# A change to a kernel

A Trainium2 kernel in Tile for eight cores. Each change is traced through the code before it is run; then its result is given, and at the end why.

## The inputs

From the reference program:

~~~python
kernel_name = 'mk_xattn_seq_d1_seqx_r4_0fcf36'
~~~

The reference program's inputs, by name, type and shape, before any split over the cores:

~~~text
x: bfloat16 [16, 256, 512]
ctx_2048: bfloat16 [16, 256, 512]
L0_xattn_Wq: bfloat16 [256, 256]
L0_xattn_Wk: bfloat16 [256, 256]
L0_xattn_Wv: bfloat16 [256, 256]
L0_xattn_Wo: bfloat16 [256, 256]
L0_xattn_ln_q_g: bfloat16 [256]
L0_xattn_ln_q_b: bfloat16 [256]
L0_xattn_ln_kv_g: bfloat16 [256]
L0_xattn_ln_kv_b: bfloat16 [256]
L0_xattn_ffn_ln_g: bfloat16 [256]
L0_xattn_ffn_ln_b: bfloat16 [256]
L0_xattn_W1: bfloat16 [256, 512]
L0_xattn_b1: bfloat16 [512]
L0_xattn_W2: bfloat16 [512, 256]
L0_xattn_b2: bfloat16 [256]
~~~

## The kernel

This version passes the check below. Lines that stand in the diff are not repeated here, as marked.

~~~python
import math
import numpy as np
import ml_dtypes
import concourse.bass as bass
import concourse.tile as tile
from concourse import mybir
from concourse.libnrt import get_dma_mask_from_physical, logical_to_physical_core_id
BF = mybir.dt.bfloat16
F32 = mybir.dt.float32
I32 = mybir.dt.int32
ALU = mybir.AluOpType
ACT = mybir.ActivationFunctionType
AX = mybir.AxisListType
ET = mybir.EngineType
C, T, H, DH, NB = 256, 512, 16, 16, 2
EPS = 1e-5
SAFE_QK2 = 57600.0
def input_shard_spec():
    ax = ("core_a", "core_b", "hbm")
    return {"x": (ax, None, None), "ctx_2048": (ax, None, None)}
def _consts():
    pos = np.arange(T, dtype=np.float64)[:, None]
    div = np.exp(np.arange(0, C, 2, dtype=np.float64) * (-math.log(10000.0) / C))
    ang = pos * div
    pe = np.zeros((T, C))
    pe[:, 0::2] = np.sin(ang)
    pe[:, 1::2] = np.cos(ang)
    pe = pe.T.reshape(2, 128, T).transpose(1, 0, 2).reshape(128, 2 * T)
    ident = np.eye(128)
    mean = np.full((128, 128), 1.0 / C)
    ones = np.ones((128, 128))
# ... lines 32 to 76 stand in the diff
        w1 = cst.tile([128, 2, 2 * C], BF, name="w1")
        w2 = cst.tile([128, 4, C], BF, name="w2")
        nc.sync.dma_start(out=wo[:], in_=W["Wo"].rearrange("(k p) c -> p k c", p=128))
# ... lines 80 to 385 stand in the diff
                me = int(arm) % 128
                if rank:
                    cc.remote_dma(
                        land[i][:, rank, :], ob[i][:].rearrange("p k t -> p (k t)"), remote_sem=cc.sems[i],
                        pid=to % 8, routing_id=arm.pa.rid, dma_engine_mask=get_dma_mask_from_physical(me, to),
                    )
                else:
                    cc.wait_entry_barrier(synchronizes=[land[i][:]])
                    tot = 0
                    for r in range(1, 8):
# ... lines 396 to 423 stand in the diff
~~~

## The check

Each version is built for the chip and then run in the instruction-level simulator with its race detector on. The run must end, and the outputs must be finite and agree with the reference within bounds. A version can fail by a data race, a semaphore race, a deadlock, NaN or inf, wrong values, a read of memory that it has not written, or a refusal by the build. The simulator fills memory that was never written with NaN and refuses most reads of bytes that still belong to an earlier tile. Tile gives a tile its slot at its first write; tiles of one tag take their slots in the order in which the code first writes them, while other ready work may be reordered; a deadlock over slots is found when the kernel is built. The race detector takes semaphore waits and drains, with what follows from them, as order. Queue order serves between TensorE's matmuls and transposes, except in the row-tile case below; on another engine it does not order a compute instruction's write after an earlier compute instruction's read, whatever the distance. It also counts as data races, when nothing orders them, two engines on one PSUM bank and 32-partition quadrant, reads included; two matmuls from different row tiles of one tiling mode into one bank and quadrant; and two Pool instructions in which different Q7 cores both read or both write the same 16 partitions, the cores being counted from each operand's start partition. A wait on an engine's compute instruction covers its earlier compute instructions. Most reads of SBUF or PSUM bytes last written under another tensor's name are refused, padding included.

## Change 1, to the kernel above

~~~diff
--- before.py
+++ after.py
@@ -32,45 +32,60 @@
     blk = np.zeros((128, 8))
     blk[np.arange(128), np.arange(128) // 16] = 1.0
     small = np.concatenate([ident, mean, ones, blk], axis=1)
-    return pe.astype(ml_dtypes.bfloat16), small.astype(ml_dtypes.bfloat16)
+    return pe.astype(ml_dtypes.bfloat16), small.astype(ml_dtypes.bfloat16), blk.astype(np.float32)
 def kernel(tc: tile.TileContext, ins: dict, outs: list) -> None:
     nc = tc.nc
     W = {k.replace("L0_xattn_", ""): v for k, v in ins.items()}
     x_d, c_d, out_d = ins["x"], ins["ctx_2048"], outs[0]
-    pe_np, small_np = _consts()
+    pe_np, small_np, mask_np = _consts()
     pe_d, small_d = nc.inline_tensor(pe_np, name="pe_tab"), nc.inline_tensor(small_np, name="small_tab")
+    mask_d = nc.inline_tensor(mask_np, name="mask_tab")
     from contextlib import ExitStack
     with ExitStack() as es:
         pool = lambda name, bufs, **k: es.enter_context(tc.tile_pool(name=name, bufs=bufs, **k))
         cst = pool("cst", 1)
         wk = pool("wk", 2)
-        pp = pool("pp", 8)
+        pp = pool("pp", 10)
         psS = pool("psS", 3, space=bass.MemoryType.PSUM)
         psV = pool("psV", 1, space=bass.MemoryType.PSUM)
         psM = pool("psM", 1, space=bass.MemoryType.PSUM)
-        land = [cst.tile([128, 8, 2 * n], BF, name=f"land{i}") for i, n in enumerate((T, T // 2, T // 2))]
+        pieces = [(0, 0, T), (1, 0, 384), (1, 384, 128)]
+        land = [cst.tile([128, 8, 2 * n], BF, name=f"land{i}") for i, (_, _, n) in enumerate(pieces)]
         cc = es.enter_context(
             tc.collective(replica_groups=[list(range(8))], shared_outs=[l[:] for l in land], sems=3)
         )
-        xr, cr = [], []
-        for b in range(NB):
-            xr.append(cst.tile([128, 2, T], BF, name=f"xr{b}"))
-            cr.append(cst.tile([128, 2, T], BF, name=f"cr{b}"))
+        es.enter_context(tc.manual_schedule(engines={ET.Activation}))
+        mm = nc.tensor.matmul
+        V, G, A = nc.vector, nc.gpsimd, nc.scalar
+        xr = [cst.tile([128, 2, T], BF, name=f"xr{b}") for b in range(NB)]
+        cr = [cst.tile([128, 2, T], BF, name=f"cr{b}") for b in range(NB)]
         pe = cst.tile([128, 2, T], BF, name="pe")
         small = cst.tile([128, 392], BF, name="small")
+        mask = cst.tile([128, 8], F32, name="mask")
+        wqkv = cst.tile([128, 2, 3, C], BF, name="wqkv")
+        vec = {}
         view = lambda d, b: d[b].rearrange("(k p) t -> p k t", p=128)
-        nc.sync.dma_start(out=cr[0][:], in_=view(c_d, 0))
-        nc.sync.dma_start(out=pe[:], in_=pe_d[:].rearrange("p (k t) -> p k t", k=2))
-        nc.sync.dma_start(out=xr[0][:], in_=view(x_d, 0))
-        nc.scalar.dma_start(out=small[:], in_=small_d[:])
-        wqkv = cst.tile([128, 2, 3, C], BF, name="wqkv")
-        for i, n in ((1, "Wk"), (0, "Wq"), (2, "Wv")):
-            nc.scalar.dma_start(out=wqkv[:, :, i, :], in_=W[n].rearrange("(k p) c -> p k c", p=128))
-        vec = {}
-        for n in ("ln_kv_g", "ln_q_g", "ln_q_b", "ln_kv_b", "ffn_ln_g", "ffn_ln_b", "b1", "b2"):
+        ldw = lambda eng, i, n: eng.dma_start(out=wqkv[:, :, i, :], in_=W[n].rearrange("(k p) c -> p k c", p=128))
+        def ldv(n):
             k = 4 if n == "b1" else 2
             vec[n] = cst.tile([128, k], BF, name="v_" + n)
-            nc.gpsimd.dma_start(out=vec[n][:], in_=W[n].rearrange("(k p) -> p k", p=128))
+            G.dma_start(out=vec[n][:], in_=W[n].rearrange("(k p) -> p k", p=128))
+        nc.sync.dma_start(out=xr[0][:], in_=view(x_d, 0))
+        A.dma_start(out=pe[:], in_=pe_d[:].rearrange("p (k t) -> p k t", k=2))
+        nc.sync.dma_start(out=cr[0][:], in_=view(c_d, 0))
+        A.dma_start(out=small[:], in_=small_d[:])
+        ldw(nc.sync, 0, "Wq")
+        ldw(A, 1, "Wk")
+        for n in ("ln_q_g", "ln_kv_g", "ln_q_b"):
+            ldv(n)
+        ldw(nc.sync, 2, "Wv")
+        G.dma_start(out=mask[:], in_=mask_d[:])
+        dum = cst.tile([128, 4], F32, name="dum")
+        neghalf = cst.tile([128, 4], F32, name="neghalf")
+        V.memset(neghalf[:], -0.5)
+        A.activation(dum[:], neghalf[:], ACT.Exp)
+        for n in ("ln_kv_b", "ffn_ln_g", "ffn_ln_b", "b1", "b2"):
+            ldv(n)
         nc.sync.dma_start(out=cr[1][:], in_=view(c_d, 1))
         nc.sync.dma_start(out=xr[1][:], in_=view(x_d, 1))
         wo = cst.tile([128, 2, C], BF, name="wo")
@@ -80,306 +95,367 @@
         nc.sync.dma_start(out=w1[:], in_=W["W1"].rearrange("(k p) c -> p k c", p=128))
         nc.sync.dma_start(out=w2[:], in_=W["W2"].rearrange("(k p) c -> p k c", p=128))
         ident, meanm, ones, blk = (small[:, 0:128], small[:, 128:256], small[:, 256:384], small[:, 384:392])
-        neghalf = cst.tile([128, 4], F32, name="neghalf")
-        nc.gpsimd.memset(neghalf[:], -0.5)
-        QT = [cst.tile([128, 4, T], BF, name=f"QT{b}") for b in range(NB)]
-        KT = [cst.tile([128, 4, T], BF, name=f"KT{b}") for b in range(NB)]
+        QM = [cst.tile([128, H, T], BF, name=f"QM{b}") for b in range(NB)]
+        KA = [[cst.tile([128, T], BF, name=f"KA{b}{e}") for e in range(2)] for b in range(NB)]
+        KB = [[cst.tile([128, T], BF, name=f"KB{b}{e}") for e in range(2)] for b in range(NB)]
         VA = [cst.tile([128, 4, H, 17], BF, name=f"VA{b}") for b in range(NB)]
         for b in range(NB):
-            nc.gpsimd.memset(KT[b][:], 1.0)
-            nc.gpsimd.memset(QT[b][:], 0.0)
-            nc.gpsimd.memset(VA[b][:], 1.0)
-        mm = nc.tensor.matmul
+            for e in range(2):
+                G.memset(KB[b][e][:], 1.0)
+            G.memset(VA[b][:], 1.0)
         def misc(shape, dt=F32, big=False):
             if big:
                 return psS.tile(shape, dt, name="S")
             return psM.tile(shape, dt, name="M")
         wc = cst.tile([128, 2, 3, C], BF, name="wc")
         w1c = cst.tile([128, 2, 2 * C], BF, name="w1c")
-        bias = cst.tile([128, 8], F32, name="bias")
+        bq = cst.tile([128, 2], F32, name="bq")
         b1f = cst.tile([128, 4], F32, name="b1f")
         b2f = cst.tile([128, 2], F32, name="b2f")
         gf = cst.tile([128, 2], F32, name="gf")
         bqf = cst.tile([128, 2], F32, name="bqf")
         bvc = cst.tile([128, 2], BF, name="bvc")
-        def centre(dst, src, g, n, big):
+        def centre(dst, src, g, n, ps):
             wg = wk.tile([128, 2, n], BF, name="wg", tag=f"wg{n}")
             for k in range(2):
-                nc.vector.tensor_scalar(wg[:, k, :], src[:, k], g[:, k : k + 1], None, ALU.mult)
-            ps = misc([128, n], big=big)
-            for k in range(2):
-                mm(ps[:], meanm, wg[:, k, :], start=k == 0, stop=k == 1)
-            for k in range(2):
-                nc.vector.tensor_tensor(dst[:, k], wg[:, k, :], ps[:], ALU.subtract)
-        def prep_qkv():
-            for i, g in ((1, "ln_kv_g"), (0, "ln_q_g"), (2, "ln_kv_g")):
-                centre(wc[:, :, i, :], wqkv[:, :, i, :], vec[g], C, True)
-            ps = misc([128, 2, 2], big=True)
-            for hh in range(2):
+                V.tensor_scalar(wg[:, k, :], src[:, k], g[:, k : k + 1], None, ALU.mult)
+            for k in range(2):
+                mm(ps, meanm, wg[:, k, :], start=k == 0, stop=k == 1)
+            for k in range(2):
+                V.tensor_tensor(dst[:, k], wg[:, k, :], ps, ALU.subtract)
+        def matvec(ps, w, v, n):
+            for m in range(n):
                 for k in range(2):
-                    mm(ps[:, 0, hh : hh + 1], wqkv[:, k, 0, hh * 128 : hh * 128 + 128], vec["ln_q_b"][:, k : k + 1],
-                       start=k == 0, stop=k == 1)
-            nc.vector.tensor_copy(bias[:, 0:2], ps[:, 0, :])
+                    mm(ps[:, m : m + 1], w[:, k, m * 128 : m * 128 + 128], v[:, k : k + 1], start=k == 0, stop=k == 1)
         def prep_rest():
-            centre(w1c, w1, vec["ffn_ln_g"], 2 * C, False)
+            ps = misc([128, T])
+            centre(w1c, w1, vec["ffn_ln_g"], 2 * C, ps[:])
             yield
             ps = misc([128, 8])
-            for hh in range(2):
-                for k in range(2):
-                    mm(ps[:, hh : hh + 1], wqkv[:, k, 2, hh * 128 : hh * 128 + 128], vec["ln_kv_b"][:, k : k + 1],
-                       start=k == 0, stop=k == 1)
-            for m in range(4):
-                for k in range(2):
-                    mm(ps[:, 2 + m : 3 + m], w1[:, k, m * 128 : m * 128 + 128], vec["ffn_ln_b"][:, k : k + 1],
-                       start=k == 0, stop=k == 1)
-            nc.vector.tensor_copy(bvc[:], ps[:, 0:2])
-            nc.vector.tensor_tensor(b1f[:], ps[:, 2:6], vec["b1"][:], ALU.add)
-            nc.vector.tensor_copy(b2f[:], vec["b2"][:])
+            matvec(ps[:, 0:2], wqkv[:, :, 2, :], vec["ln_kv_b"], 2)
+            matvec(ps[:, 2:6], w1, vec["ffn_ln_b"], 4)
+            V.tensor_copy(bvc[:], ps[:, 0:2])
+            V.tensor_tensor(b1f[:], ps[:, 2:6], vec["b1"][:], ALU.add)
+            V.tensor_copy(b2f[:], vec["b2"][:])
             yield
             ps = misc([128, 2])
-            for hh in range(2):
-                for k in range(2):
-                    mm(ps[:, hh : hh + 1], wo[:, k, hh * 128 : hh * 128 + 128], bvc[:, k : k + 1], start=k == 0, stop=k == 1)
-            nc.vector.tensor_copy(gf[:], vec["ln_q_g"][:])
-            nc.vector.tensor_tensor(bqf[:], ps[:], vec["ln_q_b"][:], ALU.add)
-            yield
-        def stats(xp, n, big, sq_eng):
-            sq = wk.tile([128, 2, T], BF, name="sq")
-            if sq_eng == "act":
-                nc.scalar.activation(sq[:, :, :n], xp, ACT.Square)
-            elif sq_eng == "dve":
-                nc.vector.tensor_tensor(sq[:, :, :n], xp, xp, ALU.mult)
-            else:
-                nc.gpsimd.tensor_tensor(sq[:, :, :n], xp, xp, ALU.mult)
-            nt = n // 128
-            ps = misc([128, 2, 4], big=big)
+            matvec(ps, wo, bvc, 2)
+            V.tensor_copy(gf[:], vec["ln_q_g"][:])
+            V.tensor_tensor(bqf[:], ps[:], vec["ln_q_b"][:], ALU.add)
+            yield
+        def stat_mm(ps, xp, sq, n):
             for i, src in enumerate((xp, sq)):
-                for t in range(nt):
+                for t in range(n // 128):
                     for k in range(2):
                         mm(ps[:, i, t : t + 1], src[:, k, t * 128 : t * 128 + 128], meanm[:, 0:1], start=k == 0, stop=k == 1)
-            st = wk.tile([128, 2, 4], F32, name="st")
-            nc.vector.tensor_copy(st[:, :, :nt], ps[:, :, :nt])
+        def rstd(ps, n):
+            nt = n // 128
+            st = wk.tile([128, 2, 4], F32, name="st", bufs=4)
+            V.tensor_copy(st[:, :, :nt], ps[:, :, :nt])
             nm2 = wk.tile([128, 4], F32, name="nm2")
-            nc.vector.scalar_tensor_tensor(nm2[:, :nt], st[:, 0, :nt], -1.0, st[:, 0, :nt], ALU.mult, ALU.mult)
+            V.scalar_tensor_tensor(nm2[:, :nt], st[:, 0, :nt], -1.0, st[:, 0, :nt], ALU.mult, ALU.mult)
             ve = wk.tile([128, 4], F32, name="ve")
-            nc.vector.scalar_tensor_tensor(ve[:, :nt], st[:, 1, :nt], EPS, nm2[:, :nt], ALU.add, ALU.add)
+            V.scalar_tensor_tensor(ve[:, :nt], st[:, 1, :nt], EPS, nm2[:, :nt], ALU.add, ALU.add)
             rs = wk.tile([128, 4], F32, name="rs", bufs=4)
-            nc.gpsimd.tensor_tensor(rs[:, :nt], ve[:, :nt], neghalf[:, :nt], ALU.pow)
+            G.tensor_tensor(rs[:, :nt], ve[:, :nt], neghalf[:, :nt], ALU.pow)
             return st, rs
         def bcast(ps, col, n):
             dg = wk.tile([128, T], BF, name="dg")
             for t in range(n // 128):
-                nc.vector.tensor_scalar(dg[:, t * 128 : t * 128 + 128], ident, col[:, t : t + 1], None, ALU.mult)
+                V.tensor_scalar(dg[:, t * 128 : t * 128 + 128], ident, col[:, t : t + 1], None, ALU.mult)
             mm(ps, ones, dg[:, :n], start=True, stop=True)
-        qn = [cst.tile([128, 2, T], BF, name=f"qn{b}") for b in range(NB)]
-        flag = [cst.tile([1, 1], I32, name=f"flag{b}") for b in range(NB)]
-        sqq = [cst.tile([128, 2, 2, T], BF, name=f"sqq{b}") for b in range(NB)]
-        def repack(dst, src):
-            for g in range(4):
-                lo = 64 * (g % 2)
-                for j in range(4):
-                    nc.sync.dma_start(
-                        out=dst[32 * j : 32 * j + 16, g, :],
-                        in_=src[lo + 16 * j : lo + 16 * j + 16, g // 2, :],
-                    )
-        def pre(b, big):
-            eng = "act" if big else "pool"
-            v = nc.vector if big else nc.gpsimd
-            cp = wk.tile([128, 2, T], BF, name="cp")
-            xp = wk.tile([128, 2, T], BF, name="xp")
-            v.tensor_tensor(cp[:], cr[b][:], pe[:], ALU.add)
-            v.tensor_tensor(xp[:], xr[b][:], pe[:], ALU.add)
-            st, rs = stats(cp, T, big, eng)
-            yield
-            ps = misc([128, T], big=big)
-            bcast(ps[:], rs, T)
-            bck = wk.tile([128, T], BF, name="bck")
-            nc.vector.tensor_copy(bck[:], ps[:])
-            yield
-            kc = wk.tile([128, 2, T], BF, name="kc")
-            for hh in range(2):
-                ps = misc([128, T], big=big)
-                for k in range(2):
-                    mm(ps[:], wc[:, k, 1, hh * 128 : hh * 128 + 128], cp[:, k, :], start=k == 0, stop=k == 1)
-                nc.vector.tensor_tensor(kc[:, hh, :], ps[:], bck[:], ALU.mult)
-                yield
-            repack(KT[b], kc)
-            st, rsx = stats(xp, T, big, eng)
-            yield
-            mr = wk.tile([128, 4], F32, name="mr")
-            nc.vector.tensor_tensor(mr[:], st[:, 0, :], rsx[:], ALU.mult)
-            bcx = wk.tile([128, 2, T], BF, name="bcx")
-            for i, col in enumerate((rsx, mr)):
-                ps = misc([128, T], big=big)
-                bcast(ps[:], col, T)
-                nc.vector.tensor_copy(bcx[:, i, :], ps[:])
-                yield
-            qc = wk.tile([128, 2, T], BF, name="qc")
-            for hh in range(2):
-                ps = misc([128, T], big=big)
-                for k in range(2):
-                    mm(ps[:], wc[:, k, 0, hh * 128 : hh * 128 + 128], xp[:, k, :], start=k == 0, stop=k == 1)
-                qt = wk.tile([128, T], BF, name="qt")
-                nc.vector.tensor_tensor(qt[:], ps[:], bcx[:, 0, :], ALU.mult)
-                nc.vector.tensor_scalar(qc[:, hh, :], qt[:], bias[:, hh : hh + 1], None, ALU.add)
-                yield
-            repack(QT[b], qc)
+        def proj(ps, i, e, src):
+            for k in range(2):
+                mm(ps, wc[:, k, i, e * 128 : e * 128 + 128], src[:, k, :], start=k == 0, stop=k == 1)
+        rq = [cst.tile([128, 2, T], BF, name=f"rq{b}") for b in range(NB)]
+        bcs = [cst.tile([128, 3, T], BF, name=f"bcs{b}") for b in range(NB)]
+        qcs = [cst.tile([128, 2, T], BF, name=f"qc{b}") for b in range(NB)]
+        cp = [cst.tile([128, 2, T], BF, name=f"cp{b}") for b in range(NB)]
+        xp = [cst.tile([128, 2, T], BF, name=f"xp{b}") for b in range(NB)]
+        prod = cst.tile([1, 2], F32, name="prod")
+        flag = cst.tile([1, 1], I32, name="flag")
+        def k_done(b, e):
+            G.tensor_copy(KB[b][e][64:128, :], KA[b][e][64:128, :])
+        def q_heads(b, e, qt, hs):
+            for j in hs:
+                V.tensor_scalar(QM[b][:, 8 * e + j, :], qt, bq[:, e : e + 1], mask[:, j : j + 1], ALU.add, ALU.mult)
+        def q_done(b, e, qt):
+            V.tensor_scalar(qcs[b][:, e, :], qt, bq[:, e : e + 1], None, ALU.add)
+        def job_k(b, e):
+            ps = misc([128, T])
+            proj(ps[:], 1, e, cp[b])
+            V.tensor_tensor(KA[b][e][:], ps[:], bcs[b][:, 0, :], ALU.mult)
+            k_done(b, e)
+            yield
+        def job_q(b, e):
+            ps = misc([128, T])
+            proj(ps[:], 0, e, xp[b])
+            qt = wk.tile([128, T], BF, name="qt")
+            V.tensor_tensor(qt[:], ps[:], bcs[b][:, 1, :], ALU.mult)
+            q_heads(b, e, qt[:], range(4))
+            yield
+            q_heads(b, e, qt[:], range(4, 8))
+            q_done(b, e, qt[:])
+            yield
+        def job_v(b, rs):
             for tt in range(2):
-                ps = misc([128, 2, C], big=big)
+                ps = misc([128, 2, C])
                 for t in range(2):
                     kt = tt * 2 + t
                     for k in range(2):
-                        mm(ps[:, t, :], cp[:, k, kt * 128 : kt * 128 + 128], wc[:, k, 2, :], start=k == 0, stop=k == 1)
+                        mm(ps[:, t, :], cp[b][:, k, kt * 128 : kt * 128 + 128], wc[:, k, 2, :], start=k == 0, stop=k == 1)
                 for t in range(2):
                     kt = tt * 2 + t
-                    nc.vector.tensor_scalar(
+                    V.tensor_scalar(
                         VA[b][:, kt, :, 0:16], ps[:, t, :].rearrange("p (h d) -> p h d", h=H), rs[:, kt : kt + 1], None, ALU.mult
                     )
                 yield
-            for k in range(2):
-                v.tensor_tensor(qn[b][:, k, :], xp[:, k, :], bcx[:, 0, :], ALU.mult)
-                v.tensor_tensor(qn[b][:, k, :], qn[b][:, k, :], bcx[:, 1, :], ALU.subtract)
-            nc.gpsimd.tensor_tensor(sqq[b][:, 0], qc[:], qc[:], ALU.mult)
-            nc.gpsimd.tensor_tensor(sqq[b][:, 1], kc[:], kc[:], ALU.mult)
-            ps = misc([128, 2, 4, 2, 8], big=big)
+        def job_mr(b, st, rsx):
+            mr = wk.tile([128, 4], F32, name="mr")
+            V.tensor_tensor(mr[:], st[:, 0, :], rsx[:], ALU.mult)
+            ps = misc([128, T])
+            bcast(ps[:], mr, T)
+            V.tensor_copy(bcs[b][:, 2, :], ps[:])
+            yield
+        def job_res(b):
+            for k in range(2):
+                G.tensor_tensor(rq[b][:, k, :], xp[b][:, k, :], bcs[b][:, 1, :], ALU.mult)
+                G.tensor_tensor(rq[b][:, k, :], rq[b][:, k, :], bcs[b][:, 2, :], ALU.subtract)
+                V.tensor_scalar(rq[b][:, k, :], rq[b][:, k, :], gf[:, k : k + 1], bqf[:, k : k + 1], ALU.mult, ALU.add)
+            yield
+        def job_check(b):
+            sqq = wk.tile([128, 2, 2, T], BF, name="sqq", bufs=1)
+            G.tensor_tensor(sqq[:, 0], qcs[b][:], qcs[b][:], ALU.mult)
+            for e in range(2):
+                G.tensor_tensor(sqq[:, 1, e], KA[b][e][:], KA[b][e][:], ALU.mult)
+            yield
+            ps = misc([128, 2, 4, 2, 8])
             for i in range(2):
                 for t in range(4):
-                    for hh in range(2):
-                        mm(ps[:, i, t, hh, :], sqq[b][:, i, hh, t * 128 : t * 128 + 128], blk, start=True, stop=True)
+                    for e in range(2):
+                        mm(ps[:, i, t, e, :], sqq[:, i, e, t * 128 : t * 128 + 128], blk, start=True, stop=True)
             mx = wk.tile([128, 2], BF, name="mx")
-            nc.vector.tensor_reduce(mx[:], ps[:].rearrange("p i t h e -> p i (t h e)"), AX.X, ALU.max)
-            yield
-            ps = misc([1, 2, 128], big=big)
+            V.tensor_reduce(mx[:], ps[:].rearrange("p i t h e -> p i (t h e)"), AX.X, ALU.max)
+            yield
+            ps = misc([1, 2, 128])
             for i in range(2):
                 mm(ps[:, i, :], mx[:, i : i + 1], ident, start=True, stop=True)
             m2 = wk.tile([1, 2], F32, name="m2")
-            nc.vector.tensor_reduce(m2[:], ps[:], AX.X, ALU.max)
-            pr = wk.tile([1, 1], F32, name="pr")
-            nc.vector.tensor_tensor(pr[:], m2[:, 0:1], m2[:, 1:2], ALU.mult)
-            nc.vector.tensor_scalar(flag[b][:], pr[:], SAFE_QK2, None, ALU.is_gt)
-            yield
-        def guard(b):
-            val = nc.values_load(flag[b][0:1, 0:1], engines=[ET.PE, ET.DVE], min_val=0, max_val=1,
-                                 skip_runtime_bounds_check_because="a comparison writes 0 or 1")
-            with tc.If(val != 0):
-                for g in range(4):
-                    mt = wk.tile([128, 4, 4, 32], BF, name="mt")
-                    nc.vector.memset(mt[:], 0.0)
-                    for t in range(4):
-                        for j in range(4):
-                            ps = psS.tile([128, T], F32, name="S")
-                            mm(ps[:], QT[b][32 * j : 32 * j + 16, g, t * 128 : t * 128 + 128], KT[b][32 * j : 32 * j + 16, g, :],
-                               start=True, stop=True)
-                            nc.vector.tensor_reduce(mt[:, t, j, 16:17], ps[:], AX.X, ALU.max, negate=True)
-                    ps = psS.tile([128, T], F32, name="S")
-                    for t in range(4):
-                        mm(ps[:, t * 128 : t * 128 + 128], mt[:, t].rearrange("p j e -> p (j e)"), ident, start=True, stop=True)
-                    nc.vector.tensor_tensor(QT[b][:, g, :], QT[b][:, g, :], ps[:], ALU.add)
-        ctxs = {}
-        def attention(b, q0, nq, jobs, out_ctx):
-            kpb = T // nq
-            quads = [(g, kk) for g in range(4) for kk in range(4 // kpb)]
-            ntq = nq // 128
-            St, Pt, pv = {}, {}, {}
-            def qk(i):
-                g, kk = quads[i]
-                for u in range(2):
-                    S = psS.tile([128, 2, T], F32, name="S")
-                    St[i, u] = S
-                    for jj in range(2):
-                        j = 2 * u + jj
-                        for m in range(kpb):
-                            kt = kk * kpb + m
-                            mm(S[:, jj, m * nq : m * nq + nq], KT[b][32 * j : 32 * j + 17, g, kt * 128 : kt * 128 + 128],
-                               QT[b][32 * j : 32 * j + 17, g, q0 : q0 + nq], start=True, stop=True)
-            def ex(i):
-                for u in range(2):
-                    P = pp.tile([128, 2, T], BF, name="P")
-                    Pt[i, u] = P
-                    nc.scalar.activation(P[:], St.pop((i, u))[:], ACT.Exp, scale=0.25)
-            def pvm(i):
-                g, kk = quads[i]
-                if kk == 0:
-                    pv[g] = psV.tile([128, ntq, 4, 17], F32, name="pv")
-                first = kk == 0
-                for u in range(2):
-                    P = Pt.pop((i, u))
-                    for jj in range(2):
-                        for m in range(kpb):
-                            kt = kk * kpb + m
-                            for t in range(ntq):
-                                j = 2 * u + jj
-                                mm(pv[g][:, t, j, :], P[:, jj, m * nq + t * 128 : m * nq + t * 128 + 128], VA[b][:, kt, 4 * g + j, :],
-                                   start=first, stop=kt == 3, skip_group_check=True)
-                                first = False
-                if kk == 4 // kpb - 1:
+            V.tensor_reduce(m2[:], ps[:], AX.X, ALU.max)
+            V.tensor_tensor(prod[:, b : b + 1], m2[:, 0:1], m2[:, 1:2], ALU.mult)
+            yield
+        def pre0():
+            b = 0
+            wg = wk.tile([128, 2, 2, C], BF, name="wg0", bufs=1)
+            sq = [wk.tile([128, 2, T], BF, name="sq") for _ in range(2)]
+            pa = psS.tile([128, 2, T], F32, name="S")
+            pb = psS.tile([128, 2, T], F32, name="S")
+            pc = psS.tile([128, 2, T], F32, name="S")
+            pst = psM.tile([128, 2, 2, 4], F32, name="M")
+            sts = []
+            for k in range(2):
+                V.tensor_tensor(xp[b][:, k], xr[b][:, k], pe[:, k], ALU.add)
+                A.activation(sq[0][:, k], xp[b][:, k], ACT.Square)
+            stat_mm(pst[:, 0], xp[b], sq[0], T)
+            for k in range(2):
+                V.tensor_tensor(cp[b][:, k], cr[b][:, k], pe[:, k], ALU.add)
+                A.activation(sq[1][:, k], cp[b][:, k], ACT.Square)
+            stx, rsx = rstd(pst[:, 0], T)
+            pst2 = psV.tile([128, 2, 4], F32, name="pv")
+            stat_mm(pst2, cp[b], sq[1], T)
+            for i, g in ((0, "ln_q_g"), (1, "ln_kv_g")):
+                for k in range(2):
+                    V.tensor_scalar(wg[:, k, i, :], wqkv[:, k, i, :], vec[g][:, k : k + 1], None, ALU.mult)
+                for k in range(2):
+                    mm(pa[:, i, 0:C], meanm, wg[:, k, i, :], start=k == 0, stop=k == 1)
+                for k in range(2):
+                    V.tensor_tensor(wc[:, k, i, :], wg[:, k, i, :], pa[:, i, 0:C], ALU.subtract)
+            stc, rsc = rstd(pst2, T)
+            proj(pb[:, 0, :], 0, 0, xp[b])
+            proj(pb[:, 1, :], 1, 0, cp[b])
+            qraw = wk.tile([128, T], BF, name="qraw", bufs=1)
+            kraw = wk.tile([128, T], BF, name="kraw", bufs=1)
+            A.copy(qraw[:], pb[:, 0, :])
+            A.copy(kraw[:], pb[:, 1, :])
+            ps = psM.tile([128, 2], F32, name="M")
+            matvec(ps, wqkv[:, :, 0, :], vec["ln_q_b"], 2)
+            V.tensor_copy(bq[:], ps[:])
+            bcast(pc[:, 0, :], rsx, T)
+            bcast(pc[:, 1, :], rsc, T)
+            qt = wk.tile([128, T], BF, name="qt")
+            V.tensor_tensor(qt[:], qraw[:], pc[:, 0, :], ALU.mult)
+            q_heads(b, 0, qt[:], range(0, 2))
+            V.tensor_tensor(KA[b][0][:], kraw[:], pc[:, 1, :], ALU.mult)
+            k_done(b, 0)
+            A.copy(bcs[b][:, 1, :], pc[:, 0, :])
+            A.copy(bcs[b][:, 0, :], pc[:, 1, :])
+            def rest():
+                ps = misc([128, T])
+                centre(wc[:, :, 2, :], wqkv[:, :, 2, :], vec["ln_kv_g"], C, ps[:, 0:C])
+                q_heads(b, 0, qt[:], range(2, 4))
+                yield from job_v(b, rsc)
+                q_heads(b, 0, qt[:], range(4, 8))
+                q_done(b, 0, qt[:])
+                yield
+                yield from job_k(b, 1)
+                yield from job_q(b, 1)
+                yield from prep_rest()
+                yield from job_mr(b, stx, rsx)
+                yield from job_res(b)
+                yield from job_check(b)
+            return rest()
+        def pre1():
+            b = 1
+            G.tensor_tensor(cp[b][:], cr[b][:], pe[:], ALU.add)
+            G.tensor_tensor(xp[b][:], xr[b][:], pe[:], ALU.add)
+            res = []
+            for src in (cp[b], xp[b]):
+                sq = wk.tile([128, 2, T], BF, name="sq")
+                G.tensor_tensor(sq[:], src[:], src[:], ALU.mult)
+                ps = misc([128, 2, 4])
+                stat_mm(ps, src, sq, T)
+                res.append(rstd(ps, T))
+                yield
+            (stc, rsc), (stx, rsx) = res
+            for i, col in enumerate((rsc, rsx)):
+                ps = misc([128, T])
+                bcast(ps[:], col, T)
+                V.tensor_copy(bcs[b][:, i, :], ps[:])
+                yield
+            for e in range(2):
+                yield from job_k(b, e)
+                yield from job_q(b, e)
+            yield from job_v(b, rsc)
+            yield from job_mr(b, stx, rsx)
+            yield from job_res(b)
+            yield from job_check(b)
+            mxp = wk.tile([1, 1], F32, name="mxp")
+            V.tensor_reduce(mxp[:], prod[:], AX.X, ALU.max)
+            V.tensor_scalar(flag[:], mxp[:], SAFE_QK2, None, ALU.is_gt)
+        def ksel(b, h):
+            return (KA if h % 8 < 4 else KB)[b][h // 8]
+        def fill(b):
+            for e in range(2):
+                V.memset(KA[b][e][64:65, :], 1.0)
+            for h in range(H):
+                row = 64 if h % 8 < 4 else 0
+                mt = wk.tile([128, 4, 128], BF, name="mt", bufs=1)
+                V.memset(mt[:], 0.0)
+                for t in range(4):
+                    ps = psM.tile([128, T], F32, name="M")
+                    mm(ps[:], QM[b][:, h, t * 128 : t * 128 + 128], ksel(b, h)[:], start=True, stop=True)
+                    V.tensor_reduce(mt[:, t, row : row + 1], ps[:], AX.X, ALU.max, negate=True)
+                ps = psM.tile([128, T], F32, name="M")
+                for t in range(4):
+                    mm(ps[:, t * 128 : t * 128 + 128], mt[:, t], ident, start=True, stop=True)
+                V.tensor_tensor(QM[b][:, h, :], QM[b][:, h, :], ps[:], ALU.add)
+        ctx = [cst.tile([128, n // 128, C], BF, name=f"ctx{i}") for i, (_, _, n) in enumerate(pieces)]
+        class Unit:
+            def __init__(self, piece, pair, kk):
+                self.b, self.q0, self.nq = pieces[piece]
+                self.piece, self.pair, self.kk = piece, pair, kk
+                self.kpb = T // self.nq if self.nq in (128, 256) else 1
+                self.ctx = ctx[piece]
+            def tiles(self):
+                for jj in range(2):
+                    for m in range(self.kpb):
+                        yield jj, 2 * self.pair + jj, self.kk * self.kpb + m, m * self.nq
+            def qk(self, S=None):
+                self.S = S if S is not None else psS.tile([128, 2, T], F32, name="S")
+                for jj, h, kt, o in self.tiles():
+                    mm(self.S[:, jj, o : o + self.nq], ksel(self.b, h)[:, kt * 128 : kt * 128 + 128],
+                       QM[self.b][:, h, self.q0 : self.q0 + self.nq], start=True, stop=True)
+            def ex(self):
+                n = self.nq * self.kpb
+                self.P = pp.tile([128, 2, T], BF, name="P")
+                A.activation(self.P[:, :, :n], self.S[:, :, :n], ACT.Exp, scale=0.25)
+            def pvm(self, state):
+                ntq = self.nq // 128
+                g = self.pair // 2
+                first = self.pair % 2 == 0 and self.kk == 0
+                if first:
+                    state["pv"] = psV.tile([128, ntq, 4, 17], F32, name="pv")
+                pv = state["pv"]
+                for jj, h, kt, o in self.tiles():
+                    for t in range(ntq):
+                        mm(pv[:, t, h % 4, :], self.P[:, jj, o + t * 128 : o + t * 128 + 128], VA[self.b][:, kt, h, :],
+                           start=first, stop=kt == 3, skip_group_check=True)
+                        first = False
+                if self.pair % 2 == 1 and self.kk == 4 // self.kpb - 1:
                     rc = wk.tile([128, 4, 4], F32, name="rc")
-                    nc.vector.reciprocal(rc[:, :ntq], pv[g][:, :, :, 16])
-                    for t in range(ntq):
-                        nc.vector.tensor_tensor(
-                            out_ctx[:, t, 64 * g : 64 * g + 64].rearrange("p (j d) -> p j d", j=4),
-                            pv[g][:, t, :, 0:16],
-                            rc[:, t, :].unsqueeze(2).to_broadcast([128, 4, 16]),
-                            ALU.mult,
-                        )
-            n = len(quads)
-            qk(0)
-            for i in range(n):
-                ex(i)
-                if i + 1 < n:
-                    qk(i + 1)
-                if i >= 1:
-                    pvm(i - 1)
-                next(jobs, None)
-            pvm(n - 1)
-        def post(b, q0, nq, ctx, ob, big, gelu_gate=None):
-            ntq = nq // 128
-            sqe = "dve" if big else "pool"
-            tp = misc([128, 2, T], BF, big=big)
+                    V.reciprocal(rc[:, :ntq], pv[:, :, :, 16])
+                    V.tensor_tensor(
+                        self.ctx[:, :, 64 * g : 64 * g + 64].rearrange("p t (j d) -> p t j d", j=4),
+                        pv[:, :, :, 0:16],
+                        rc[:, :ntq].unsqueeze(3).to_broadcast([128, ntq, 4, 16]),
+                        ALU.mult,
+                    )
+        def units(piece):
+            nq = pieces[piece][2]
+            kpb = T // nq if nq in (128, 256) else 1
+            return [Unit(piece, p, kk) for p in range(8) for kk in range(4 // kpb)]
+        ob = [cst.tile([128, 2, n], BF, name=f"ob{i}") for i, (_, _, n) in enumerate(pieces)]
+        hs = [cst.tile([128, 4, n], BF, name=f"hs{i}") for i, (_, _, n) in enumerate(pieces)]
+        hp = {}
+        rr = [cst.tile([128, 2, n], BF, name=f"rr{i}") for i, (_, _, n) in enumerate(pieces)]
+        def post_a(i, tail=False):
+            b, q0, n = pieces[i]
+            ntq = n // 128
+            tp = misc([128, 2, T], BF, big=tail)
             for t in range(ntq):
                 for k in range(2):
-                    nc.tensor.transpose(tp[:, k, t * 128 : t * 128 + 128], ctx[:, t, k * 128 : k * 128 + 128], ident)
-            cT = wk.tile([128, 2, T], BF, name="cT")
-            nc.vector.tensor_copy(cT[:, :, :nq], tp[:, :, :nq])
-            yield
-            rq = wk.tile([128, 2, T], BF, name="rq")
-            r = wk.tile([128, 2, T], BF, name="r")
-            for k in range(2):
-                nc.vector.tensor_scalar(rq[:, k, :nq], qn[b][:, k, q0 : q0 + nq], gf[:, k : k + 1], bqf[:, k : k + 1], ALU.mult, ALU.add)
+                    nc.tensor.transpose(tp[:, k, t * 128 : t * 128 + 128], ctx[i][:, t, k * 128 : k * 128 + 128], ident)
+            cT = wk.tile([128, 2, T], BF, name="cT", bufs=1)
+            V.tensor_copy(cT[:, :, :n], tp[:, :, :n])
+            yield
+            r = rr[i]
+            sq = wk.tile([128, 2, T], BF, name="sq")
             for m in range(2):
-                ps = misc([128, T], big=big)
+                ps = misc([128, T], big=tail)
                 for k in range(2):
-                    mm(ps[:, :nq], wo[:, k, m * 128 : m * 128 + 128], cT[:, k, :nq], start=k == 0, stop=k == 1)
-                nc.vector.tensor_tensor(r[:, m, :nq], ps[:, :nq], rq[:, m, :nq], ALU.add)
-                yield
-            st, rs = stats(r[:, :, :nq], nq, big, sqe)
-            yield
-            ps = misc([128, T], big=big)
-            bcast(ps[:, :nq], rs, nq)
+                    mm(ps[:, :n], wo[:, k, m * 128 : m * 128 + 128], cT[:, k, :n], start=k == 0, stop=k == 1)
+                V.tensor_tensor(r[:, m, :], ps[:, :n], rq[b][:, m, q0 : q0 + n], ALU.add)
+                if tail:
+                    V.tensor_tensor(sq[:, m, :n], r[:, m, :], r[:, m, :], ALU.mult)
+                else:
+                    G.tensor_tensor(sq[:, m, :n], r[:, m, :], r[:, m, :], ALU.mult)
+                yield
+            ps = misc([128, 2, 4], big=tail)
+            stat_mm(ps, r, sq, n)
+            st, rs = rstd(ps, n)
+            yield
+            ps = misc([128, T], big=tail)
+            bcast(ps[:, :n], rs, n)
+            rz = wk.tile([128, 2, T], BF, name="rz", bufs=1)
             bc = wk.tile([128, T], BF, name="bcr")
-            nc.vector.tensor_copy(bc[:, :nq], ps[:, :nq])
-            rz = wk.tile([128, 2, T], BF, name="rz")
-            for k in range(2):
-                nc.vector.tensor_tensor(rz[:, k, :nq], r[:, k, :nq], bc[:, :nq], ALU.mult)
-            yield
-            h = wk.tile([128, 4, T], BF, name="h")
+            V.tensor_copy(bc[:, :n], ps[:, :n])
+            for k in range(2):
+                V.tensor_tensor(rz[:, k, :n], r[:, k, :], bc[:, :n], ALU.mult)
+            yield rz
+        def w1_mm(ps, rz, m, n):
+            for k in range(2):
+                mm(ps, w1c[:, k, m * 128 : m * 128 + 128], rz[:, k, :n], start=k == 0, stop=k == 1)
+        def post_w1(i, rz):
+            n = pieces[i][2]
+            hp[i] = wk.tile([128, 4, n], F32, name="hp", tag="hp", bufs=1, padded_shape=[128, 4, T])
             for m in range(4):
-                ps = misc([128, T], big=big)
-                for k in range(2):
-                    mm(ps[:, :nq], w1c[:, k, m * 128 : m * 128 + 128], rz[:, k, :nq], start=k == 0, stop=k == 1)
-                nc.scalar.activation(h[:, m, :nq], ps[:, :nq], ACT.Gelu, bias=b1f[:, m : m + 1])
-                yield
+                ps = misc([128, T])
+                w1_mm(ps[:, :n], rz, m, n)
+                V.tensor_scalar(hp[i][:, m, :], ps[:, :n], b1f[:, m : m + 1], None, ALU.add)
+                yield
+        def gelu(i):
+            A.activation(hs[i][:], hp[i][:], ACT.Gelu)
+        def post_w2(i, tail=False):
+            n = pieces[i][2]
             for m in range(2):
-                ps = misc([128, T], big=big)
+                ps = misc([128, T], big=tail)
                 for k in range(4):
-                    mm(ps[:, :nq], w2[:, k, m * 128 : m * 128 + 128], h[:, k, :nq], start=k == 0, stop=k == 3)
-                nc.vector.scalar_tensor_tensor(ob[:, m, :], ps[:, :nq], b2f[:, m : m + 1], r[:, m, :nq], ALU.add, ALU.add)
-                yield
-        pieces = [(0, 0, T), (1, 0, T // 2), (1, T // 2, T // 2)]
-        ob = [cst.tile([128, 2, n], BF, name=f"ob{i}") for i, (_, _, n) in enumerate(pieces)]
+                    mm(ps[:, :n], w2[:, k, m * 128 : m * 128 + 128], hs[i][:, k, :], start=k == 0, stop=k == 3)
+                V.scalar_tensor_tensor(ob[i][:, m, :], ps[:, :n], b2f[:, m : m + 1], rr[i][:, m, :], ALU.add, ALU.add)
+                yield
         def send(i):
             b, q0, n = pieces[i]
-            dst = lambda r: out_d[2 * r + b].rearrange("(k p) t -> p k t", p=128)[:, :, q0 : q0 + n]
+            dst = lambda k: out_d[:, k * 128 : k * 128 + 128, q0 : q0 + n].rearrange("(r b) p t -> b p r t", b=2)[b]
             for arm in tc.SwitchCoreId([ET.Pool, ET.SP], n=128):
                 rank = arm.logical % 8
                 to = logical_to_physical_core_id(arm.logical - rank, arm.node_id_4)
@@ -396,28 +472,98 @@
                         src = logical_to_physical_core_id(arm.logical + r, arm.node_id_4)
                         tot += bin(get_dma_mask_from_physical(src, to)).count("1")
                     cc.wait_inc(cc.sems[i], tot, acquire=[land[i][:]])
-                    nc.sync.dma_start(out=dst(0), in_=ob[i][:])
-                    for r in range(1, 8):
-                        nc.sync.dma_start(out=dst(r), in_=land[i][:, r, :].rearrange("p (k t) -> p k t", k=2))
-        def chain(*gens):
-            for g in gens:
-                yield from g
+                    for k in range(2):
+                        nc.sync.dma_start(out=dst(k)[:, 0], in_=ob[i][:, k, :])
+                        nc.sync.dma_start(out=dst(k)[:, 1:8], in_=land[i][:, 1:8, k * n : k * n + n])
         def run(g):
-            for _ in g:
+            last = None
+            for last in g:
                 pass
-        ctx = [cst.tile([128, n // 128, C], BF, name=f"ctx{i}") for i, (_, _, n) in enumerate(pieces)]
-        prep_qkv()
-        run(pre(0, True))
-        guard(0)
-        j0 = chain(prep_rest(), pre(1, False))
-        attention(0, 0, T, j0, ctx[0])
-        run(j0)
-        guard(1)
-        j1 = post(0, 0, T, ctx[0], ob[0], False)
-        attention(1, 0, T // 2, j1, ctx[1])
-        j2 = chain(j1, post(1, 0, T // 2, ctx[1], ob[1], False))
-        attention(1, T // 2, T // 2, j2, ctx[2])
-        run(j2)
-        run(post(1, T // 2, T // 2, ctx[2], ob[2], True))
-        for i in range(3):
-            send(i)
+            return last
+        from collections import deque
+        jobs = deque()
+        def step():
+            while jobs:
+                try:
+                    next(jobs[0])
+                    return
+                except StopIteration:
+                    jobs.popleft()
+        def post0():
+            rz = None
+            for rz in post_a(0):
+                if rz is None:
+                    yield
+            yield from post_w1(0, rz)
+            yield
+            yield
+            gelu(0)
+            yield from post_w2(0)
+            send(0)
+        def post1():
+            rz = None
+            for rz in post_a(1):
+                if rz is None:
+                    yield
+            yield from post_w1(1, rz)
+        U = units(0) + units(1) + units(2)
+        n0, n1 = len(units(0)), len(units(0)) + len(units(1))
+        jobs.append(pre0())
+        U[0].qk()
+        U[1].qk()
+        jobs.append(pre1())
+        state = {}
+        done = 0
+        for i, u in enumerate(U):
+            u.ex()
+            if i + 2 < len(U):
+                U[i + 2].qk()
+            step()
+            lag = 4 if i < 8 else 1
+            if i + 1 in (n0, n1):
+                lag = 0
+            while done <= i - lag:
+                U[done].pvm(state)
+                done += 1
+            if i + 1 == n0:
+                while jobs:
+                    step()
+                val = nc.values_load(flag[0:1, 0:1], engines=[ET.PE, ET.DVE, ET.Activation], min_val=0, max_val=1,
+                                     skip_runtime_bounds_check_because="a comparison writes 0 or 1")
+                with tc.If(val != 0):
+                    fill(0)
+                    st2 = {}
+                    for w in units(0):
+                        w.qk()
+                        w.ex()
+                        w.pvm(st2)
+                    fill(1)
+                    for w in U[n0 : n0 + 2]:
+                        w.qk(w.S)
+                jobs.append(post0())
+            if i + 1 == n1:
+                while jobs:
+                    step()
+                jobs.append(post1())
+        while done < len(U):
+            U[done].pvm(state)
+            done += 1
+        while jobs:
+            step()
+        gelu(1)
+        ga = post_a(2, True)
+        next(ga)
+        next(ga)
+        g2 = post_w2(1, True)
+        next(g2)
+        next(ga)
+        next(ga)
+        next(g2)
+        rz = next(ga)
+        send(1)
+        ps = psS.tile([128, 4, 128], F32, name="S")
+        for m in range(4):
+            w1_mm(ps[:, m, :], rz, m, 128)
+            A.activation(hs[2][:, m, :], ps[:, m, :], ACT.Gelu, bias=b1f[:, m : m + 1])
+        run(post_w2(2, True))
+        send(2)
~~~

### Trace

1. Hunks in order.
 - `_consts` also returns an F32 mask, held as `mask_tab`.
 - `pp` grows from 8 to 10 bufs. Pieces become 512, 384 and 128 columns, and `land` follows.
 - `manual_schedule` covers Activation. Loads are reordered.
 - QT/KT with `repack` become masked QM and KA/KB, with Pool `memset` and Pool `k_done`.
 - `pre0`, `pre1` and job generators replace `pre`. One `flag` and one `If` now also cover Activation.
 - `Unit` replaces `attention`. `post_*`, `hp`, `hs` and `rr` are new.
 - `send` stores by k, and `send(0)` is called inside the loop.

2. PSUM space. An S tile `[128, 2, T]` F32 is 4096 B, two banks, so three take 6 banks. psV takes 1 and psM takes 1, for 8 in all. `tp` is bf16 `[128,2,512]`, 2048 B. pv is 4·4·17·4 = 1088 B. This fits.

3. SBUF per partition.
 - cst: land 32768, xr/cr 8192, pe 2048, small 784, wqkv 3072, wo/w1/w2 5120, QM 32768, KA/KB 8192, VA 4352, wc/w1c 5120, rq 4096, bcs 6144, qcs/cp/xp 12288, ctx 4096, ob 4096, hs 8192, rr 4096. With small tiles this is about 146 KB.
 - wk: wg512 4096, wg256 2048, wg0 2048, sq 4096, dg 2048, qt 2048, qraw and kraw 2048, sqq 4096, mt 1024, cT 2048, rz 2048, bcr 2048, hp 8192, about 38.5 KB with small ones.
 - pp: 20480.
 - The sum is near 205000 of about 212,800. About 8 KB remains.

4. Are all Q and K bytes written before a read? `q_heads` writes every row of QM through `mask[:, j]`, zeros included. `U[0..3]` need heads 0 and 1, written in `pre0`. `U[4].qk` is issued at i=2, and the step at i=0 already ran `q_heads(..., range(2, 4))`. `U[8].qk` is at i=6, and heads 4–7 are written at step 2. `U[16]` needs e=1, finished at step 5. KB rows 0–63 are ones and meet zero rows of QM; rows 64–127 come from KA. `U[32].qk` at i=30 needs QM[1], written around steps 18–20. The mathematics and the order hold.

5. PV groups. `first` is true only for an even pair with kk=0, and then only on the first matmul. That start clears the bank's bits, so other columns overwrite and later ones add. For nq=384, kpb=1 and o=0, and `ex` reads only 384 columns. For nq=128, kpb=4, so one kk with four offsets fills 512. The close condition `kk == 4 // kpb - 1` gives 3 and 0. All four heads of g are complete by then.

6. Could slots deadlock with Activation in code order? `ex(i)` needs `qk(i)`; `qk(i+2)` needs the slot of S(i−1), freed by `ex(i-1)`. In the `If`, S32 and S33 stay live and each redone unit uses the third slot and frees it. P has at most about five live tiles. `gelu(0)` waits on `hp`, from PE and DVE through psM, none of which waits on a later ACT instruction. The loop `while jobs: step()` ends because generators are popped. No cycle appears.

7. Operands. `q_heads` has two F32 pointer scalars, the shared dtype the Trainium skill asks for. Each DVE instruction has at most one PSUM input. The final ctx multiply has three free dims, the three of the `tensor_tensor` layout. Pool never touches PSUM. ACT and DVE both read `pc[:, 0, :]`; the bank tracker orders two engines in one tensor's bank.

8. `send`. `"(r b) p t -> b p r t"` puts row 2r+b at r, as before. `land[i][:, 1:8, k * n : k * n + n]` matches the sender's `(k t)`. Each piece keeps its own semaphore. An early `send(0)` can hold a queue at rank 0, but no other core's send depends on that.

9. Pool instructions with a shifted start. `G.tensor_copy(KB[b][e][64:128, :], KA[b][e][64:128, :])` starts at partition 64. Counted from the start partition, cores 0–3 handle 64–127. Every other Pool instruction spans 128 partitions, where cores 4–7 handle 64–127. Such pairs need an order that the queue alone does not give; the Trainium skill says consecutive Pool instructions are no barrier between Q7 cores.
 - `memset` of KB to the copy: DVE waits on the later `pow` (rs) before building `dg`, KA comes after that, and the copy waits on KA. That pair is ordered if the memsets are queued before the `pow`.
 - Copy (0,1) to `G.tensor_tensor(sqq[:, 1, e], KA[b][e][:], ...)`: both read KA[0][1] partitions 64–127, by cores 0–3 and 4–7. The second needs DVE's KA, produced without waiting for the copy. KB[0][1]'s first reader is `U[24].qk`, issued at i=22, while `job_check(0)` starts near step 11. DVE does wait on the `job_res` subtraction, which covers the copy, but sqq needs no DVE result that follows that wait. No printed line orders the two.
 - Copy against `G.tensor_tensor(cp[b][:], cr[b][:], pe[:], ALU.add)` for b=1: they share no data, so nothing orders them either, and both write partitions 64–127 with different cores.
 A data dependency does not exist between two reads, so a tracker of RAW, WAR and WAW has no cause to add a wait here.

10. Remaining places. The tail calls of `ga` and `g2` step through cT, m0, W2 m0, m1, stats, W2 m1 and then rz, so `rz` is a tile. `hp[1]` takes its slot after `gelu(0)`. `prod` has both columns written before `mxp`.

11. Ranking. Values, space, slots and first writes close. The open place is step 9: a half-range Pool copy beside full-range Pool instructions, where different Q7 cores read, and in some pairs write, the same partitions without a wait. The forecast is a data race reported there, with doubt over whether the builder adds a Pool wait or other waits happen to cover it.

Verdict before the run: it fails with a data race (chance of passing: 45 in 100).

### Result

The version passed the check.

## Why change 1 passed

A near version read memory that it had not written, or went out of bounds:

~~~text
concourse.bass_interp.WorkerFailure: Worker process crashed during simulation: 1 (exit code 1), 2 (exit code 1), 3 (exit code 1), 4 (exit code 1), 5 (exit code 1), 6 (exit code 1), 7 (exit code 1), 8 (exit code 1)
Worker 1 raised RuntimeError: Attempt to read data for sbuf tensor QM0_164 (id: 30) accessed memory that's uninitialized
(The other workers' errors are in this exception's `raised`, and on stderr.)
~~~

From that version to this one:

~~~diff
--- before.py
+++ after.py
@@ -293,6 +293,7 @@
                 ps = misc([128, T])
                 centre(wc[:, :, 2, :], wqkv[:, :, 2, :], vec["ln_kv_g"], C, ps[:, 0:C])
+                q_heads(b, 0, qt[:], range(2, 4))
                 yield from job_v(b, rsc)
-                q_heads(b, 0, qt[:], range(2, 8))
+                q_heads(b, 0, qt[:], range(4, 8))
                 q_done(b, 0, qt[:])
                 yield
~~~

The tightest spot is head supply in piece 0. The loop calls `U[i + 2].qk()` before `step()`, so `U[4].qk`, the first unit of pair 1 and reader of heads 2 and 3, is issued at i=2 ahead of that trip's step. Only steps 0 and 1 come before it.

In this version step 0 runs `centre(...)`, then `q_heads(b, 0, qt[:], range(2, 4))`, then the first half of `job_v`. Heads 2 and 3 therefore have a writer before their reader in code order, and Tile makes the matmul wait for it. Heads 4 to 7 follow at step 2, well before `U[8].qk` at i=6.

In the near version steps 0 and 1 held only `centre` and the two yields of `job_v`. `q_heads(b, 0, qt[:], range(2, 8))` came at step 2, after `U[4].qk` in code order. The message says a read of `QM0_164` met uninitialized memory. It names no instruction, but by the printed order `U[4].qk`, on heads 2 and 3, is the only read of QM[0] issued ahead of its writer. No dependency can point to a writer that comes later.

The rule is from the code's issue order and the check's refusal of unwritten reads. Later heads have slack: `U[16].qk` comes at i=14 against step 4, and `U[32].qk` at i=30 against step 19.

The trace in hindsight. Step 9 went wrong. It held that `G.tensor_copy(KB[b][e][64:128, :], KA[b][e][64:128, :])` is unordered against full-range Pool work, on the ground that a tracker "has no cause to add a wait here". That is a guess about the builder's behaviour, not a printed line. The check counts such pairs as data races and the run reported none, so waits ordered them in this build; whether Tile added those waits or others happened to cover the pairs is not shown by any printed text. The hazard of different cores on the same partitions remains real on trn2.

The step also skipped a nearer pair: `job_res` issues its Pool products at step 10, before the `sqq` products at step 11.

Step 4 did find the decisive line and its trip numbers. Its "steps 18–20" for QM[1] is loose: heads 0 to 7 come at steps 19 and 20, heads 8 to 15 at 22 and 23, still before their readers. The printed loop showed that step 4 covered the sharpest risk; an unproved builder omission should have weighed less.

To carry over. When a generator's steps feed a loop that issues its consumer ahead of each step, count the trip at which each slice is first read and the step that writes it. An ordering fault that rests on what the builder is supposed not to add deserves less weight than one shown by printed lines.
